# A change to a kernel

A Trainium2 kernel in raw Bass. Each change is traced through the code before it is run; then its result is given, and at the end why.

## The inputs

From the reference program:

~~~python
kernel_name = 'mk_flamingo_gated_d4_seqx_r4_a23e6f'
~~~

The reference program's inputs, by name, type and shape:

~~~text
x: float32 [8, 256, 256]
ctx_1024: float32 [8, 256, 256]
mask_BxS2_bf1: bool [8, 256]
g_xattn: float32 [4]
g_ffn: float32 [4]
L0_ffn_w_gate: float32 [704, 256]
L0_ffn_w_up: float32 [704, 256]
L0_ffn_w_down: float32 [256, 704]
L1_xattn_Wq: float32 [256, 1024]
L1_xattn_Wk: float32 [256, 1024]
L1_xattn_Wv: float32 [256, 1024]
L1_xattn_Wo: float32 [1024, 256]
L1_xattn_bo: float32 [256]
L1_ffn_gate_W: float32 [8, 256]
L1_ffn_w1_e: float32 [8, 256, 1024]
L1_ffn_w3_e: float32 [8, 256, 1024]
L1_ffn_w2_e: float32 [8, 1024, 256]
L1_ffn_w1_s: float32 [8, 256, 128]
L1_ffn_w3_s: float32 [8, 256, 128]
L1_ffn_w2_s: float32 [8, 128, 256]
L2_xattn_W_out: float32 [256, 256]
L2_xattn_b_out: float32 [256]
L2_ffn_w_gate: float32 [768, 256]
L2_ffn_w_up: float32 [768, 256]
L2_ffn_w_down: float32 [256, 768]
L3_ffn_w_gate: float32 [1024, 256]
L3_ffn_w_up: float32 [1024, 256]
L3_ffn_w_down: float32 [256, 1024]
~~~

## The kernel

This version passes the check below. Parts that the changes do not touch are left out, as marked.

~~~python
from contextlib import ExitStack
import concourse.bass as bass
from concourse import mybir
P = 128
F32 = mybir.dt.float32
F32R = mybir.dt.float32r
BF16 = mybir.dt.bfloat16
U32 = mybir.dt.uint32
I32 = mybir.dt.int32
I16 = mybir.dt.int16
U16 = mybir.dt.uint16
U8 = mybir.dt.uint8
# ... lines 13 to 16 left out
TILES = B * S // P
# ... lines 18 to 22 left out
class Chain:
    def __init__(self, sem, per):
        self.sem, self.per = sem, per
    def turn(self, eng, n):
        self.eng, self.n, self.j = eng, n, 0
        return self
    def link(self, ins):
        ins.then_inc(self.sem, 1)
        self.j += 1
        assert self.j <= self.per
        self.eng.wait_ge(self.sem, self.n * self.per + self.j)
# ... lines 34 to 38 left out
    def sem(self, name):
        return self.ctx.enter_context(self.nc.semaphore(name))
# ... lines 41 to 63 left out
    def sem(self, name):
        self.sems.append(self.nc.alloc_semaphore(f"{self.name}_{name}"))
        return self.sems[-1]
# ... lines 67 to 80 left out
def schedule(eng, n, steps):
    most = max(lag for lag, _ in steps)
    def turn(u, par):
        for lag, step in steps:
# ... lines 85 to 100 left out
class Norm:
    def __init__(self, core, st, slots=2):
        self.core, self.nc, self.slots = core, core.nc, slots
# ... lines 104 to 147 left out
    def vector_apply(self, dve, t, par):
        dve.wait_ge(self.rstd_ready, t + 1)
        self.nc.vector.tensor_scalar(self.core.xn[:, t, :], self.core.x[:, t, :], self.mv[:, par, 0:1],
# ... lines 151 to 192 left out
        before = [b + c for b, c in zip(self.base, self.count)]
# ... lines 194 to 208 left out
        core.c_list = nc.dram_tensor("turned_context", [B, P, KD, S], F32, kind="Internal").ap()
        self.c_list = core.c_list
        st = Stage(nc, ctx, "kv")
# ... lines 212 to 282 left out
def stage_fast_attention(nc, core, ins):
# ... lines 284 to 286 left out
    with ExitStack() as ctx:
        first = Norm(core, Stage(nc, ctx, "load"), 4)
        st = Stage(nc, ctx, "fa")
# ... lines 290 to 323 left out
        def _(pe):
# ... lines 325 to 333 left out
            def score(b):
# ... lines 335 to 337 left out
                for ct in range(KD):
                    for h in range(2):
                        last = nc.tensor.matmul(ps_s[:, b % 2, ct, :], core.xn[:, 2 * b + h, ct * P:(ct + 1) * P],
# ... lines 341 to 469 left out
    def __init__(self, nc, st, name, width, once=False):
# ... lines 471 to 530 left out
        st = Stage(nc, ctx, "f4n")
# ... lines 532 to 548 left out
def stage_fp4_ffn(nc, core, ins):
# ... lines 550 to 555 left out
    with ExitStack() as outer:
# ... lines 557 to 561 left out
        with ExitStack() as ctx:
# ... lines 563 to 587 left out
            def _(dve):
# ... lines 589 to 626 left out
                for n in range(2):
                    quant_x.find_max(dve, n, core.xn[:, n, :])
# ... lines 629 to 631 left out
                    quant_x.divide(dve, n, core.xn[:, n, :])
# ... lines 633 to 687 left out
        with ExitStack() as ctx:
# ... lines 689 to 828 left out
            def _(dve):
# ... lines 830 to 839 left out
                quant.find_max(dve, 2, core.xn[:, 2, :])
# ... lines 841 to 843 left out
                quant.divide(dve, 2, core.xn[:, 2, :])
# ... lines 845 to 848 left out
                for t in range(TILES):
# ... lines 850 to 852 left out
                    if more:
                        quant.find_max(dve, n, core.xn[:, n, :])
# ... lines 855 to 865 left out
                    if more:
                        quant.divide(dve, n, core.xn[:, n, :])
# ... lines 868 to 892 left out
def stage_cross_attention(nc, core, ins):
# ... lines 894 to 900 left out
    with ExitStack() as ctx:
        st = Stage(nc, ctx, "ca")
# ... lines 903 to 923 left out
        def walk(scores, fill, turn, weigh):
            fill(0, "x", 0)
            fill(0, "q", 0)
            def between(b, slot):
# ... lines 928 to 930 left out
                if b + 1 < B:
                    if slot == 0:
                        fill(b + 1, "x", 0)
                    elif slot in (3, 5, 8, 10):
                        fill(b + 1, "q", (3, 5, 8, 10).index(slot))
                if b >= 1:
                    if slot in (6, 9):
                        fill(b - 1, "o", slot // 9)
                    elif slot == 11:
# ... lines 940 to 969 left out
        def _(pe):
            wm, wt = Walk(main, pe), Walk(turned, pe)
            xT_bank, q_bank, eT_bank = {}, {}, {}
            def fill(b, kind, n):
# ... lines 974 to 976 left out
                if kind == "x":
                    ps, filled, xT_bank[b] = wm.fill()
                    for kt in range(KD):
                        for h in range(2):
                            last = nc.tensor.transpose(ps[:, (2 * kt + h) * P:(2 * kt + h + 1) * P],
                                                       core.xn[:, 2 * b + h, kt * P:(kt + 1) * P], core.ident[:, :])
                elif kind == "q":
# ... lines 984 to 1083 left out
        def _(dve):
# ... lines 1085 to 1090 left out
            def fill(b, kind, n):
# ... lines 1092 to 1094 left out
                elif kind == "o":
# ... lines 1096 to 1136 left out
                b, p = divmod(g, PAIRS)
                dve.wait_ge(av_done, g + 1)
                nc.vector.tensor_copy(aoT[:, b % 2, p, :], ps_av[g % 2][:, 0:S]).then_inc(ao_ready, 1)
            def first_scores(g):
                scores(g)
                if g == 1:
                    normalise(0)
            walk(first_scores, fill, turn, weigh)
        @block.gpsimd
        def _(pool):
            pool.wait_ge(bias_ready, 1)
            with pool.Fori(0, TILES) as t:
                nc.gpsimd.tensor_tensor(core.x[:, t, :], core.x[:, t, :], bias[:, :], ALU.add).then_inc(bias_added, 1)
            norm.gpsimd_all(pool)
class NextWeights:
    def __init__(self, nc, core, ins, ctx):
        st = Stage(nc, ctx, "nw")
        int_ff, bit_ff = ins["L2_ffn_w_gate"].shape[0], ins["L3_ffn_w_gate"].shape[0]
        self.int_wT, self.int_wdT = st.sb("int_wT", [P, 2, KD, int_ff]), st.sb("int_wdT", [P, int_ff // P, D])
        self.bit_wT = st.sb("bit_wT", [P, 2, KD, bit_ff], BF16)
        self.bit_wdT = st.sb("bit_wdT", [P, bit_ff // P, D], BF16)
        self.bit_scale = st.sb("bit_scale", [P, 3])
        self.x_max = st.sb("x_max", [P, TILES])
        self.local_const, self.local_in = st.sem("local_const"), st.sem("local_in")
class LocalParts:
    DH, RT = 16, 4
    def __init__(self, nc, core, ins, ctx):
        self.nc, self.ins, self.core = nc, ins, core
        st = Stage(nc, ctx, "lp")
        self.const, self.loaded = core.next_weights.local_const, core.next_weights.local_in
        self.wo, self.bias = st.sb("wo", [P, KD, D]), st.sb("bias", [P, D])
        self.ident16 = st.sb("ident16", [P, P], BF16)
        self.masks = st.sb("masks", [P, 2, 4, P], BF16)
        self.own = st.sb("own", [P, 2])
        self.ones = st.sb("ones", [P, 2, 2, self.DH])
    def load(self, sp):
        sp.dma_start(self.wo[:, :, :], self.ins["L2_xattn_W_out"].rearrange("(r p) k -> p r k", p=P)
                     ).then_inc(self.loaded, 16)
        sp.dma_start(self.bias[:, :], self.ins["L2_xattn_b_out"].partition_broadcast(P)).then_inc(self.loaded, 16)
    def gpsimd_constants(self, pool):
        nc, const, RT, DH, W = self.nc, self.const, self.RT, self.DH, 64
        R = P // RT
        own, ones, masks = self.own, self.ones, self.masks
        nc.gpsimd.memset(own[:, :], 1.0).then_inc(const, 1)
        nc.gpsimd.memset(ones[:, :, :, :], 0.0).then_inc(const, 1)
        nc.gpsimd.memset(masks[:, :, :, :], 0.0).then_inc(const, 1)
        pool.wait_ge(const, 3)
        for h in range(2):
            nc.gpsimd.memset(ones[:, h, h, :], 1.0).then_inc(const, 1)
        for r in range(RT):
            part = own[R * r:R * (r + 1), :]
            nc.gpsimd.affine_select(out=part, in_=part, compare_op=ALU.is_ge, fill=0.0, base=0,
                                    pattern=[[-DH, 2]], channel_multiplier=1).then_inc(const, 1)
            pool.wait_ge(const, 6 + 2 * r)
            nc.gpsimd.affine_select(out=part, in_=part, compare_op=ALU.is_ge, fill=0.0, base=DH - 1,
                                    pattern=[[DH, 2]], channel_multiplier=-1).then_inc(const, 1)
        for h in range(2):
            pool.wait_ge(const, 13 + h)
            half = masks[h * W:(h + 1) * W, :, :, :]
            nc.gpsimd.affine_select(out=half, in_=half, compare_op=ALU.is_ge, fill=NEG, base=W,
                                    pattern=[[0, 2], [0, 4], [-1, P]], channel_multiplier=1).then_inc(const, 1)
        pool.wait_ge(const, 15)
        nc.gpsimd.memset(masks[:, 0, 0:KD, 0:W], NEG).then_inc(const, 1)
        nc.gpsimd.tensor_copy(self.ident16[:, :], self.core.ident[:, :]).then_inc(const, 1)
    def wait_constants(self, eng):
        eng.wait_ge(self.const, 17)
def stage_moe(nc, core, ins):
    E = ins["L1_ffn_gate_W"].shape[0]
    F = ins["L1_ffn_w1_e"].shape[2]
    TOP = 2
    NS = ins["L1_ffn_w1_s"].shape[0]
    ALPHA = 0.5
    FT = F // P
    FH = FT // 2
    EARLY = 9
    LATE = TILES - EARLY
    ADDED = (2, 3, 3, 3, 2, 2, 1)
    next_w = core.next_weights
    BLOCK, WMAX = 32, 7.0
    INT_FT = next_w.int_wdT.shape[1]
# ... lines 1217 to 1222 stand in the diff
    y_list = nc.dram_tensor("moe_y_list", [ROWS, D], F32, kind="Internal").ap()
    with ExitStack() as ctx:
        st = Stage(nc, ctx, "me")
        norm = Norm(core, st)
        slot = st.sb("slot", [P, TILES, TOP], U32)
        gate = st.sb("gate", [P, TILES, TOP])
        shared_gate = st.sb("shared_gate", [P, 1])
        table = st.sb("table", [1, E + 1], I32)
        gw = st.sb("gw", [E, D])
        gwT = st.sb("gwT", [P, KD, E])
        xT = st.sb("xT", [P, KD, TILES * P])
        zeros = st.sb("zeros", [P, D])
        logits, shifted = st.sb("logits", [P, TILES, E]), st.sb("shifted", [P, TILES, E])
        top_logit = st.sb("top_logit", [P, TILES])
        ex, total, rtotal = st.sb("ex", [P, TILES, E]), st.sb("total", [P, TILES]), st.sb("rtotal", [P, TILES])
        prob = st.sb("prob", [P, TILES, E])
        best, where = st.sb("best", [P, TILES, 8]), st.sb("where", [P, TILES, 8], U32)
        expert = st.sb("expert", [P, TILES, TOP])
        iota_i, iota_e = st.sb("iota_i", [P, E], I32), st.sb("iota_e", [P, E])
        chosen = st.sb("chosen", [P, TOP, TILES, E])
        both = st.sb("both", [P, TILES, E], BF16)
        before = st.sb("before", [P, P], BF16)
        ones = st.sb("ones", [P, P], BF16)
        ranks, sums = st.sb("ranks", [P, TILES, E]), st.sb("tile_sums", [P, TILES, E])
        scan = st.sb("scan", [P, 5, TILES, E])
        tiles = st.sb("tiles", [P, 4, E])
        starts = st.sb("starts", [P, 5, E + 1])
        place = st.sb("place", [P, 3, TILES, E])
        picked, slot_f = st.sb("chosen_place", [P, TOP, TILES, E]), st.sb("slot_f", [P, TILES, TOP])
        rows = st.sb("rows", [P, BUFS, TOP, D])
        w13s, w2s = st.sb("w13s", [P, 2, KD, F]), st.sb("w2s", [P, FT, D])
        w13, w2 = st.sb("w13", [P, 2, 2, KD, F]), st.sb("w2", [P, 2, FT, D])
        x_tile, x_turned = st.sb("x_tile", [P, D]), st.sb("x_turned", [P, KD, P])
        sg, h = st.sb("sg", [P, 2, FH * P]), st.sb("h", [P, 2, FH, P])
        y = st.sb("y", [P, D])
        pieces = [w13[:, 1, 0, :, :].rearrange("p k f -> p (k f)"), w13[:, 1, 1, :, :].rearrange("p k f -> p (k f)"),
                  w2[:, 1, :, :].rearrange("p k d -> p (k d)")]
        int_w = [piece[:, 0:INT_N] for piece in pieces]
        amax, ws, wr = (st.sb(n, [P, NB]) for n in ("amax", "ws", "wr"))
        ps_g, ps_u = ([st.ps(f"ps_{n}{c}", [P, 512]) for c in range(2)] for n in "gu")
        ps_x, ps_y, ps_l, ps_r = (st.ps(n, [P, 512]) for n in ("ps_x", "ps_y", "ps_l", "ps_r"))
        gw_in, ws_in, w_in = st.sem("gw_in"), st.sem("ws_in"), [st.sem(f"w_in{j}") for j in range(2)]
        const, cleared = st.sem("const"), st.sem("cleared")
        gw_ps, gw_ready, turned, xT_ready = (st.sem(n) for n in ("gw_ps", "gw_ready", "turned", "xT_ready"))
        logits_ps, shifted_ready, exp_done = (st.sem(n) for n in ("logits_ps", "shifted_ready", "exp_done"))
        both_ready, counts_ps, slots_ready = (st.sem(n) for n in ("both_ready", "counts_ps", "slots_ready"))
        scattered, steps = st.sem("scattered"), Chain(st.sem("steps"), 200)
        x_in, x_ps, x_ready = st.sem("x_in"), st.sem("x_ps"), st.sem("x_ready")
        gate_ps, up_ps, silu_done, y_ps, y_read = (st.sem(n) for n in ("gate_ps", "up_ps", "silu_done", "y_ps", "y_read"))
        h_ready = [st.sem(f"h_ready{c}") for c in range(2)]
        late_gate_ps, late_up_ps, late_silu, late_y_ps, late_y_read = (st.sem(n) for n in (
            "late_gate_ps", "late_up_ps", "late_silu", "late_y_ps", "late_y_read"))
        late_h = [st.sem(f"late_h{c}") for c in range(2)]
        int_in, int_ready = [st.sem(f"int_in{w}") for w in range(3)], st.sem("int_ready")
        next_ps, next_copied = st.sem("next_ps"), st.sem("next_copied")
        y_out, listed_out = st.sem("y_out"), st.sem("listed_out")
        rows_in, adds, x_done = [st.sem(f"rows_in{j}") for j in range(BUFS)], Chain(st.sem("adds"), 1), st.sem("x_done")
        block = ctx.enter_context(nc.Block())
        def int_parts(w):
            if w < 2:
                return [([int_w[w][:, n * D + kt * P:n * D + (kt + 1) * P] for n in range(r0, r0 + 3)],
                         next_w.int_wT[:, w, kt, r0 * P:(r0 + 3) * P])
                        for kt in range(KD) for r0 in range(0, INT_FT, 3)]
            ff = INT_FT * P
            return [([int_w[2][:, n * ff + kt * P:n * ff + (kt + 1) * P] for n in range(2)],
                     next_w.int_wdT[:, kt, :]) for kt in range(INT_FT)]
        next_banks = (ps_l, ps_x)
        sizes = [len(int_parts(w)) for w in range(3)]
        first_part = [sum(sizes[:w]) for w in range(4)]
        def bound(eng, e):
            return eng.value_load(table[0:1, bass.ds(e, 1)], min_val=0 if eng in (nc.sync, nc.tensor) else 1,
                                  max_val=LAST)
        @block.sync
        def _(sp):
            def weights(e, buf):
                sp.dma_start(w13[:, buf, 0, :, :], ins["L1_ffn_w1_e"].rearrange("e (k p) f -> p e k f", p=P)[:, e, :, :]
                             ).then_inc(w_in[buf], 16)
                sp.dma_start(w13[:, buf, 1, :, :], ins["L1_ffn_w3_e"].rearrange("e (k p) f -> p e k f", p=P)[:, e, :, :]
                             ).then_inc(w_in[buf], 16)
                sp.dma_start(w2[:, buf, :, :], ins["L1_ffn_w2_e"].rearrange("e (k p) d -> p e k d", p=P)[:, e, :, :]
                             ).then_inc(w_in[buf], 16)
            x_tiles = x_list.rearrange("(t p) d -> p t d", p=P)
            def load_x(k):
                sp.dma_start(x_tile[:, :], x_tiles[:, k, :]).then_inc(x_in, 16)
            def segment(e, e_next):
                lo, hi = bound(sp, e), bound(sp, e + 1)
                behind = nc.s_assert_within(lo + 1, 1, LAST)
                sp.wait_ge(x_ps, behind)
                load_x(behind)
                if e_next is not None:
                    sp.wait_ge(y_ps, lo + EARLY)
                    weights(*e_next)
                with sp.Fori(behind, hi) as k:
                    sp.wait_ge(x_ps, k + 1)
                    load_x(k + 1)
            sp.dma_start(gw[:, :], ins["L1_ffn_gate_W"]).then_inc(gw_in, 16)
            for n, shared in enumerate(("L1_ffn_w1_s", "L1_ffn_w3_s")):
                for k in range(KD):
                    sp.dma_start(w13s[:, n, k, :].rearrange("p (n f) -> p n f", n=NS),
                                 ins[shared].rearrange("n (k p) f -> p k n f", p=P)[:, k, :, :]).then_inc(ws_in, 16)
            sp.dma_start(w2s[:, :, :], ins["L1_ffn_w2_s"].rearrange("n f d -> f n d")).then_inc(ws_in, 16)
            sp.wait_ge(const, 1)
            sp.dma_start(x_list.rearrange("(t p) d -> p t d", p=P),
                         zeros[:, :].unsqueeze(1).broadcast_to([P, LAST + 1, D])).then_inc(cleared, 16)
            sp.dma_start(y_list[TOP * TILES * P:ROWS, :].rearrange("(t p) d -> p t d", p=P),
                         zeros[:, :].unsqueeze(1).broadcast_to([P, E + 1, D])).then_inc(cleared, 16)
            for w, name in enumerate(("L2_ffn_w_gate", "L2_ffn_w_up", "L2_ffn_w_down")):
                sp.dma_start(int_w[w].rearrange("p (n k) -> p n k", k=ins[name].shape[1]),
                             ins[name].rearrange("(n p) k -> p n k", p=P)).then_inc(int_in[w], 16)
            weights(0, 0)
            core.local.load(sp)
            sp.wait_ge(next_ps, first_part[3])
            weights(1, 1)
            sp.wait_ge(slots_ready, 1)
            sp.wait_ge(scattered, 16 * TILES * TOP)
            load_x(0)
            segment(0, None)
            with sp.Fori(0, E // 2 - 1) as i:
                segment(2 * i + 1, (2 * i + 2, 0))
                segment(2 * i + 2, (2 * i + 3, 1))
            segment(E - 1, None)
            sp.wait_ge(cleared, 32)
        @block.tensor
        def _(pe):
            def gate_up(c, w, x, done):
                for n, ps in ((0, ps_g[c]), (1, ps_u[c])):
                    for j in range(FH):
                        f = (c * FH + j) * P
                        for kt in range(KD):
                            last = nc.tensor.matmul(ps[:, j * P:(j + 1) * P], w[:, n, kt, f:f + P], x[:, kt, :],
                                                    start=(kt == 0), stop=(kt == KD - 1))
                    last.then_inc(done[n], 1)
            def down(c, w):
                for j in range(FH):
                    f = c * FH + j
                    last = nc.tensor.matmul(ps_y[:, 0:D], h[:, c, j, :], w[:, f, :], start=(f == 0), stop=(f == FT - 1))
                return last
            def turn_x(k):
                pe.wait_ge(x_in, 16 * (k + 1))
                for kt in range(KD):
                    last = nc.tensor.transpose(ps_x[:, kt * P:(kt + 1) * P], x_tile[:, kt * P:(kt + 1) * P],
                                               core.ident[:, :])
                last.then_inc(x_ps, 1)
            def early(t):
                for c in range(2):
                    if t >= 1:
                        pe.wait_ge(h_ready[c], t)
                    gate_up(c, w13s, xT[:, :, t * P:(t + 1) * P], (gate_ps, up_ps))
                if t >= 1:
                    pe.wait_ge(y_read, t)
                pe.wait_ge(h_ready[0], t + 1)
                down(0, w2s)
                pe.wait_ge(h_ready[1], t + 1)
                down(1, w2s).then_inc(y_ps, 1)
            def listed(k, buf):
                pe.wait_ge(x_ready, k + 1)
                for c in range(2):
                    pe.wait_ge(h_ready[c], k + EARLY)
                    gate_up(c, w13[:, buf, :, :, :], x_turned, (gate_ps, up_ps))
                pe.wait_ge(y_read, k + EARLY)
                pe.wait_ge(h_ready[0], k + (EARLY + 1))
                down(0, w2[:, buf, :, :])
                turn_x(k + 1)
                pe.wait_ge(h_ready[1], k + (EARLY + 1))
                down(1, w2[:, buf, :, :]).then_inc(y_ps, 1)
            def late(i):
                for c in range(2):
                    if i >= 1:
                        pe.wait_ge(late_h[c], i)
                    t = EARLY + i
                    gate_up(c, w13s, xT[:, :, t * P:(t + 1) * P], (late_gate_ps, late_up_ps))
                if i >= 1:
                    pe.wait_ge(late_y_read, i)
                pe.wait_ge(late_h[0], i + 1)
                down(0, w2s)
                pe.wait_ge(late_h[1], i + 1)
                down(1, w2s).then_inc(late_y_ps, 1)
            def segment(e, buf, arrived):
                lo, hi = bound(pe, e), bound(pe, e + 1)
                with pe.Fori(lo, hi) as k:
                    pe.wait_ge(w_in[buf], arrived)
                    listed(k, buf)
            def turn_int(w):
                pe.wait_ge(int_ready, w + 1)
                for g, (blocks, _) in enumerate(int_parts(w), first_part[w]):
                    if g >= 2:
                        pe.wait_ge(next_copied, g - 1)
                    for j, src in enumerate(blocks):
                        last = nc.tensor.transpose(next_banks[g % 2][:, j * P:(j + 1) * P], src, core.ident[:, :])
                    last.then_inc(next_ps, 1)
            banks = (ps_g[0], ps_g[1], ps_u[0], ps_u[1])
            for n in range(TILES // 2):
                if n >= 4:
                    pe.wait_ge(xT_ready, n - 3)
                for kt in range(KD):
                    for m in range(2):
                        last = nc.tensor.transpose(banks[n % 4][:, (2 * kt + m) * P:(2 * kt + m + 1) * P],
                                                   core.xn[:, 2 * n + m, kt * P:(kt + 1) * P], core.ident[:, :])
# ... lines 1421 to 1508 left out
        def _(dve):
# ... lines 1510 to 1533 left out
            def add_rows(t):
# ... lines 1535 to 1537 left out
                dve.wait_ge(rows_in[t % BUFS], 16 * TOP * (t // BUFS + 1))
# ... lines 1539 to 1545 left out
            link = steps.turn(dve, 0).link
# ... lines 1547 to 1575 left out
            def choose_experts():
# ... lines 1577 to 1586 left out
                link(nc.vector.tensor_scalar(gate[:, :, :], best[:, :, 0:TOP], core.tg[:, 5:6], 1.0 - ALPHA,
                                             ALU.mult, ALU.mult))
                link(nc.vector.tensor_copy(expert[:, :, :], where[:, :, 0:TOP]))
                for j in range(TOP):
# ... lines 1591 to 1593 left out
                                        ).then_inc(both_ready, 1)
            def scan_counts():
                dve.wait_ge(counts_ps, 1)
                link(nc.vector.tensor_copy(ranks[:, :, :].rearrange("p t e -> p (t e)"), ps_r[:, 0:TILES * E]))
                link(nc.vector.tensor_copy(sums[:, :, :].rearrange("p t e -> p (t e)"), ps_r[:, TILES * E:2 * TILES * E]))
                link(nc.vector.tensor_copy(scan[:, 0, :, :], sums[:, :, :]))
                for k in range(4):
                    d = 1 << k
                    link(nc.vector.tensor_copy(scan[:, k + 1, 0:d, :], scan[:, k, 0:d, :]))
                    link(nc.vector.tensor_tensor(scan[:, k + 1, d:TILES, :], scan[:, k, d:TILES, :],
                                                 scan[:, k, 0:TILES - d, :], ALU.add))
            def place_tokens():
                counts = scan[:, 4, TILES - 1, :]
                link(nc.vector.tensor_scalar(tiles[:, 0, :], counts, 1.0 / P, (P - 1) / (2.0 * P), ALU.mult, ALU.add))
                link(nc.vector.tensor_scalar(tiles[:, 1, :], tiles[:, 0, :], MAGIC, None, ALU.add))
                link(nc.vector.tensor_scalar(tiles[:, 2, :], tiles[:, 1, :], MAGIC, 1.0, ALU.subtract, ALU.max))
                link(nc.vector.memset(starts[:, 0, 0:1], 0.0))
                link(nc.vector.tensor_copy(starts[:, 0, 1:E + 1], tiles[:, 2, :]))
                for k in range(4):
                    d = 1 << k
                    link(nc.vector.tensor_copy(starts[:, k + 1, 0:d], starts[:, k, 0:d]))
                    link(nc.vector.tensor_tensor(starts[:, k + 1, d:E + 1], starts[:, k, d:E + 1],
                                                 starts[:, k, 0:E + 1 - d], ALU.add))
                first = starts[:, 4, :]
                link(nc.vector.tensor_copy(table[:, :], first[0:1, :]))
                link(nc.vector.tensor_tensor(place[:, 0, :, :], scan[:, 4, :, :], sums[:, :, :], ALU.subtract))
                link(nc.vector.tensor_tensor(place[:, 1, :, :], place[:, 0, :, :], ranks[:, :, :], ALU.add))
                link(nc.vector.scalar_tensor_tensor(place[:, 2, :, :], first[:, 0:E].unsqueeze(1).broadcast_to([P, TILES, E]),
                                                    float(P), place[:, 1, :, :], ALU.mult, ALU.add))
                for j in range(TOP):
                    link(nc.vector.tensor_tensor(picked[:, j, :, :], chosen[:, j, :, :], place[:, 2, :, :], ALU.mult))
                    link(nc.vector.tensor_reduce(slot_f[:, :, j], picked[:, j, :, :], AX.X, ALU.add))
                nc.vector.tensor_copy(slot[:, :, :], slot_f[:, :, :]).then_inc(slots_ready, 1)
            shift_logits()
            early(0)
            choose_experts()
            early(1)
            early(2)
            scan_counts()
            early(3)
            place_tokens()
            def divide_and_round(w):
                int_divide(w)
                int_round(w)
            int_max(0)
            early(4, lambda: int_scale(0), lambda: divide_and_round(0))
            int_multiply(0)
            int_max(1)
            early(5, lambda: int_scale(1), lambda: divide_and_round(1))
            int_multiply(1)
            int_max(2)
            early(6, lambda: int_scale(2), lambda: divide_and_round(2))
            int_multiply(2)
            early(7)
            early(8)
            end = bound(dve, E)
            listed(0)
            with dve.Fori(1, end) as k:
                listed(k)
            core.vector_wait(dve, y_out, 16 * end)
            core.vector_inc(listed_out)
            t = 0
            for i in range(LATE):
                for c in range(2):
                    multiply(c, 2 * i + c + 1, late_silu, late_up_ps, late_h)
                add_shared(EARLY + i, late_y_ps, i + 1, late_y_read)
                for _ in range(ADDED[i]):
                    add_rows(t)
                    t += 1
            norm.vector_apply(dve, TILES - 1, (TILES - 1) % 2)
        @block.gpsimd
        def _(pool):
            nc.gpsimd.memset(zeros[:, :], 0.0).then_inc(const, 1)
            nc.gpsimd.memset(ones[:, :], 1.0).then_inc(const, 1)
            nc.gpsimd.memset(before[:, :], 0.0).then_inc(const, 1)
            nc.gpsimd.iota(iota_i[:, :], pattern=[[1, E]], base=0, channel_multiplier=0).then_inc(const, 1)
            pool.wait_ge(const, 4)
            nc.gpsimd.affine_select(out=before[:, :], in_=before[:, :], compare_op=ALU.is_ge, fill=1.0,
                                    base=0, pattern=[[-1, P]], channel_multiplier=1).then_inc(const, 1)
            core.local.gpsimd_constants(pool)
# ... lines 1674 to 1679 stand in the diff
                        in_=core.xn[:, t, :], in_offset=None).then_inc(scattered, 16)
            pool.wait_ge(scattered, 16 * TILES * TOP)
            pool.wait_ge(listed_out, 1)
            for t in range(TILES):
# ... lines 1684 to 1689 stand in the diff
                        in_offset=bass.IndirectOffsetOnAxis(ap=slot[:, t, j:j + 1], axis=0)
                    ).then_inc(rows_in[t % BUFS], 16)
            for t in range(TILES - BUFS, TILES):
                norm.gpsimd_rstd(pool, t, t % 2)
                if t == TILES - 4:
                    pool.drain()
def stage_local_attention(nc, core, ins):
    HEADS, W = 16, 64
    DH = D // HEADS
    PAIRS = HEADS // 2
    RT = 4
    R = P // RT
    NU = 2
    UNITS = S // W
    STEPS = NU * B
    SCALE = DH ** -0.5
    tg = core.tg[:, 2:3]
    with ExitStack() as ctx:
        st = Stage(nc, ctx, "la")
        norm = Norm(core, st)
        lp = core.local
        wo, bias, ident16, masks, own, ones = lp.wo, lp.bias, lp.ident16, lp.masks, lp.own, lp.ones
        woT = st.sb("woT", [P, KD, D])
        xT = st.sb("xT", [P, 2, KD, S])
        qd = st.sb("qd", [P, 2, KD, NU, 2 * W])
        kT = st.sb("kT", [P, 2, KD, W + S])
        vn = st.sb("vn", [P, 2, UNITS, D])
        vz = st.sb("vz", [P, 2, UNITS, PAIRS, 4, DH])
        mx = st.sb("mx", [P, 2, RT, 4])
        e, eT = st.sb("e", [P, 2, RT, 4, P]), st.sb("eT", [P, 2, RT, 4, P])
        rsum = st.sb("rsum", [P, NU * KD * W])
        aoT = st.sb("aoT", [P, 2, KD, S])
        scores, turned, av, misc = Banks(st, "scores", RT), Banks(st, "turned", 2), Banks(st, "av", 1), Banks(st, "misc", 1)
        k_edge, vn_edge, vz_clear = st.sem("k_edge"), st.sem("vn_edge"), st.sem("vz_clear")
        bias_ready, bias_added = st.sem("bias_ready"), st.sem("bias_added")
        k_in, vn_in = [[st.sem(f"{n}{j}") for j in range(2)] for n in ("k_in", "vn_in")]
        q_half, q_ready, vz_ready = st.sem("q_half"), st.sem("q_ready"), st.sem("vz_ready")
        max_done = st.sem("max_done")
        recip, x_done = st.sem("recip"), st.sem("x_done")
        block = ctx.enter_context(nc.Block())
        SETS = (range(0, RT // 2), range(RT // 2, RT))
        def walk(prep_x, weights, score, turn, weigh, final, finish):
            prep_x(0)
            weights()
            score(0, 0)
            for n in range(STEPS + 1):
                b, u = divmod(n, NU)
                if n < STEPS:
                    score(n, 1)
                    turn(n, 0)
                if n + 1 < STEPS:
                    score(n + 1, 0)
                if u == 0 and b + 1 < B:
                    prep_x(b + 1)
                if n >= 1:
                    weigh(n - 1)
                if n < STEPS:
                    turn(n, 1)
                if u == 1 and b >= 1:
                    final(b - 1)
                if u == 0 and b >= 2:
                    finish(b - 2)
            final(B - 1)
            finish(B - 1)
        def nothing(*_):
            pass
        @block.sync
        def _(sp):
            ctx_d = ins["ctx_1024"]
            def load(b):
                if b >= 2:
                    sp.wait_ge(scores.filled[RT - 1], NU * (b - 1))
                sp.dma_start(kT[:, b % 2, :, W:W + S], core.c_list[b, :, :, :]).then_inc(k_in[b % 2], 16)
                if b == 0:
                    sp.wait_ge(vn_edge, 1)
                elif b >= 2:
                    sp.wait_ge(vz_ready, b - 1)
                sp.dma_start(vn[W:P, b % 2, 0, :], ctx_d[b, 0:W, :]).then_inc(vn_in[b % 2], 16)
                for nb in range(1, UNITS):
                    sp.dma_start(vn[:, b % 2, nb, :], ctx_d[b, W * (nb - 1):W * (nb + 1), :]).then_inc(vn_in[b % 2], 16)
# ... lines 1770 to 1772 left out
        def _(pe):
# ... lines 1774 to 1783 left out
            def prep(b):
                ps, filled, _ = wm.fill()
                for kt in range(KD):
                    for h in range(2):
                        last = nc.tensor.transpose(ps[:, kt * S + h * P:kt * S + (h + 1) * P],
                                                   core.xn[:, 2 * b + h, kt * P:(kt + 1) * P], core.ident[:, :])
                last.then_inc(filled, 1)
            def score(n, half):
                b, u = divmod(n, NU)
                pe.wait_ge(q_ready, n + 1)
                if n == 0 and half == 0:
                    lp.wait_constants(pe)
                    pe.wait_ge(k_edge, 1)
                if u == 0 and half == 0:
                    pe.wait_ge(k_in[b % 2], 16 * (b // 2 + 1))
                banks = [(r, ws.fill()) for r in SETS[half]]
# ... lines 1800 to 1811 left out
            def turn(n, half):
                for r in SETS[half]:
# ... lines 1814 to 1848 left out
        def _(act):
# ... lines 1850 to 1860 left out
            def exponents(n, half):
                for r in SETS[half]:
# ... lines 1863 to 1867 left out
            def turn(n, half):
                if half == 0 and n >= 2:
                    act.wait_ge(av.filled[0], n - 1)
                for r in SETS[half]:
# ... lines 1872 to 1891 left out
        def _(dve):
# ... lines 1893 to 1898 left out
            def score(n, half):
                for r in SETS[half]:
# ... lines 1901 to 1903 left out
            def weigh(n):
                b, u = divmod(n, NU)
                ps, empty = wa.drain()
                half = NU * KD * W
                nc.vector.reciprocal(rsum[:, :], ps[:, half:2 * half]).then_inc(recip, 1)
                dve.wait_ge(recip, n + 1)
                nc.vector.tensor_tensor(
                    aoT[:, b % 2, :, P * u:P * (u + 1)].rearrange("p k (n q) -> p n k q", n=NU),
                    ps[:, 0:half].rearrange("p (n k q) -> p n k q", n=NU, k=KD),
# ... lines 1913 to 1921 left out
            def finish(b):
                for h in range(2):
                    norm.vector_apply(dve, 2 * b + h, h)
                for t in (2 * b, 2 * b + 1):
                    dve.wait_ge(norm.done, t + 1)
                    nc.vector.tensor_reduce(core.next_weights.x_max[:, t:t + 1], core.xn[:, t, :], AX.X, ALU.max,
# ... lines 1928 to 1930 left out
        def _(pool):
# ... lines 1932 to 1965 left out
            def score(n, half):
                if n % NU == 0 and half == 0:
# ... lines 1968 to 1987 left out
def int_gate_first(nc, core, ins, wT, scal, magic, gate, up, tern):
# ... lines 1989 to 1998 left out
    with ExitStack() as ctx:
        st = Stage(nc, ctx, "ig")
# ... lines 2001 to 2012 left out
        xT = core.xn
# ... lines 2014 to 2021 left out
        summed, reduced, clipped, bits = st.sem("summed"), st.sem("reduced"), st.sem("clipped"), Chain(st.sem("bits"), 8)
# ... lines 2023 to 2027 left out
        ends = Chain(st.sem("ends"), 20)
# ... lines 2029 to 2155 left out
        def _(dve):
# ... lines 2157 to 2167 left out
            def quant(t):
                nc.vector.tensor_scalar(xr[:, t % 2, :], core.xn[:, t, :], scal[:, 1:2], MAGIC, ALU.mult, ALU.add
# ... lines 2170 to 2287 left out
        st = Stage(nc, ctx, "id")
# ... lines 2289 to 2374 left out
def scan_products(nc, core, ins, gd, band, p0, gm, gb, first_in, LR, TB, TG):
    NG = S // TG
    RING = B
    with ExitStack() as ctx:
        st = Stage(nc, ctx, "sp")
# ... lines 2380 to 2415 left out
        def _(pe):
            def turn(b):
                if b >= 2:
                    pe.wait_ge(xT_ready, b - 1)
                for kt in range(KD):
                    for h in range(2):
                        last = nc.tensor.transpose(ps_x[:, b % 2, kt, h * P:(h + 1) * P],
                                                   core.xn[:, 2 * b + h, kt * P:(kt + 1) * P], core.ident[:, :])
# ... lines 2424 to 2473 left out
def scan_steps(nc, core, gd, band, p0, gm, gb, first_in, y_all, LR, TB, TG):
# ... lines 2475 to 2480 left out
    with ExitStack() as ctx:
        st = Stage(nc, ctx, "ss")
# ... lines 2483 to 2637 left out
        def _(pe):
# ... lines 2639 to 2661 left out
            for m in range(SENT):
# ... lines 2663 to 2679 left out
                elif g != 2 and share:
# ... lines 2681 to 2697 left out
def stage_tail(nc, core, ins, y_all):
# ... lines 2699 to 2705 left out
    with ExitStack() as ctx:
        st = Stage(nc, ctx, "bt")
# ... lines 2708 to 2749 left out
        def _(pe):
            def turn_y(t):
                b, half = divmod(t, 2)
# ... lines 2753 to 2756 left out
                for h in range(KD):
                    last = nc.tensor.transpose(ps_yo[:, h * P:(h + 1) * P],
                                               y_all[:, h, b, half * P:(half + 1) * P], core.ident[:, :])
# ... lines 2760 to 2810 left out
        def _(act):
            nc.scalar.preload_act_table(ACT.Silu)
            act.wait_ge(const, 5)
            def scale_x(t):
# ... lines 2815 to 2818 left out
                nc.scalar.activation(xa[:, t % 2, :], core.xn[:, t, :], ACT.Identity, scale=x127[:, t:t + 1],
# ... lines 2820 to 2857 left out
        def _(dve):
# ... lines 2859 to 2870 left out
            def x_range(t):
                dve.wait_ge(norm.done, t + 1)
                nc.vector.tensor_reduce(xmax[:, t:t + 1], core.xn[:, t, :], AX.X, ALU.max, apply_absolute_value=True
# ... lines 2874 to 2951 left out
def build(nc, ins, out):
    with ExitStack() as ctx:
        core = Core(nc, ctx)
        core.out = out
        core.x = core.sb("x_res", [P, TILES, D])
        core.xn = core.sb("x_norm", [P, TILES, D])
        core.ident = core.sb("ident", [P, P])
        core.minus_half = core.sb("minus_half", [P, 1])
        core.eps = core.sb("eps", [P, 1])
        core.carrier = core.sb("carrier", [P, CARRIERS])
        core.tg = core.sb("tanh_g", [P, 8])
# ... lines 2963 to 2998 left out
~~~

## The check

Each version is built for the chip and then run in the instruction-level simulator with its race detector on. The run must end, and the outputs must be finite and agree with the reference within bounds. A version can fail by a data race, a semaphore race, a deadlock, NaN or inf, wrong values, a read of memory that it has not written, or a refusal by the build. The simulator fills memory that was never written with NaN and refuses most reads of bytes that still belong to an earlier tile.

## Change 1, to the kernel above

~~~diff
--- before.py
+++ after.py
@@ -1217,6 +1217,7 @@
     INT_N = INT_FT * D
     NB = INT_N // BLOCK
     BUFS = 6
+    AHEAD = 2
     LAST = TOP * TILES + E
     ROWS = (LAST + 1) * P
     x_list = nc.dram_tensor("moe_x_list", [ROWS, D], F32, kind="Internal").ap()
@@ -1674,6 +1675,8 @@
             pool.wait_ge(cleared, 32)
             pool.wait_ge(slots_ready, 1)
             for t in range(TILES):
+                if t >= AHEAD:
+                    pool.wait_ge(scattered, 16 * TOP * (t - AHEAD + 1))
                 for j in range(TOP):
                     nc.gpsimd.indirect_dma_start(
                         out=x_list, out_offset=bass.IndirectOffsetOnAxis(ap=slot[:, t, j:j + 1], axis=0),
@@ -1684,6 +1687,8 @@
                 if t >= BUFS:
                     norm.gpsimd_rstd(pool, t - BUFS, (t - BUFS) % 2)
                     pool.wait_ge(x_done, t - BUFS + 1)
+                elif t >= AHEAD:
+                    pool.wait_ge(rows_in[t - AHEAD], 16 * TOP)
                 for j in range(TOP):
                     nc.gpsimd.indirect_dma_start(
                         out=rows[:, t % BUFS, j, :], out_offset=None, in_=y_list,
~~~

### Trace

1. The diff, hunk by hunk.
 - Hunk 1 adds `AHEAD = 2`, a Python constant. It takes no memory.
 - Hunk 2, in the pool block's scatter loop into `x_list`, adds for t >= 2 `pool.wait_ge(scattered, 16 * TOP * (t - AHEAD + 1))`. It touches the semaphore `scattered`.
 - Hunk 3, in the gather loop into `rows`, adds a branch for 2 <= t < 6: `pool.wait_ge(rows_in[t - AHEAD], 16 * TOP)`. It touches `rows_in[0]` to `rows_in[3]`.

2. Constants. `TOP = 2` and `BUFS = 6`. `ADDED` sums to 16 and drives `add_rows(t)` over the tiles; its seven entries match `LATE = TILES - EARLY` with `EARLY = 9`, so TILES is 16. `scattered` therefore receives 32 DMA increments of 16, or 512 in all, which agrees with `pool.wait_ge(scattered, 16 * TILES * TOP)`.

3. Can either new wait hang? At t=2 the scatter loop has issued four DMAs (t=0 and t=1, two each), which together will bring 64, and the wait asks for 32. At t=8 it has issued 16 DMAs, 256 in total, and asks for 224. At t=15 it has issued 30, 480 in total, and asks for 448. The amount requested is always already issued, and those DMAs depend on nothing later on pool. The wait cannot block for ever.

4. Gather waits by hand.
 - t=2 waits for `rows_in[0] >= 32`. Two DMAs of tile 0 were issued on that semaphore, so 32 is their complete total. t=3, 4 and 5 do the same on indices 1, 2 and 3.
 - The next user of `rows_in[0]` is t=6, which is issued later in pool's program order and after the t=2 wait has passed. No other increment can contribute to that 32.
 - The branch is `elif` under `t >= BUFS`, so the old path for t >= 6 is untouched. The index t - 2 never exceeds 3, within the six entries.
 
 Each wait here takes the whole of what was issued on its semaphore, so its meaning is definite.

5. Does the scatter wait have the same property? The producer is `.then_inc(scattered, 16)` on every indirect DMA, and all tiles use one semaphore. At t=2, tile 0's DMAs (32) and tile 1's DMAs (32) may all be in flight, because no wait stands between t=0 and t=1. The value 32 is half of the 64 outstanding.

6. Is there an order that makes the first 32 belong to tile 0? All four DMAs go out on the pool queue, but issue order is not completion order. The Trainium skill's DMA page says a SWDGE transfer's increment of 16 is posted by 16 engines that finish independently. It also says that with two DMAs in flight on one semaphore, an intermediate threshold can be met by the later one's early completions. For example, tile 0's two DMAs could have given 10 + 12 and tile 1's 6 + 4, totalling 32 with neither tile 0 transfer finished. Different sets of increments can meet the wait.

7. Does something else close it? Before the loop stand `pool.wait_ge(cleared, 32)` and `pool.wait_ge(slots_ready, 1)`, and neither concerns `scattered`. Within the loop the only other wait is the new one. At t=3 it asks for 64; six DMAs, 96, are then issued, so the threshold again falls among outstanding increments. The same holds up to t=15, with 448 of 480. No line gives each tile its own semaphore, in contrast to `rows_in[t % BUFS]`. The older waits on `scattered`, on sync and on pool, ask for 512, the full sum, and are definite.

8. Does the ambiguous wait damage data? It guards no buffer: `slot` and `core.xn` are only read by the scatters, and the consumers still wait for 512. Values would stay right, so no F, E or G follows from it. The fault is in the wait itself, which the check's race detector judges as a semaphore race irrespective of the data.

9. Remaining places. No tile is added, so space does not change. No operand is new, and `wait_ge` on pool is already used on these semaphores. In the gather loop pool's later `norm.gpsimd_rstd` calls keep their order. Nothing more is found there.

10. Weighing. The gather waits should hold, since each asks for all increments issued on its slot's semaphore. The scatter wait at t=2 takes 32 out of 64 outstanding on one shared semaphore, with no completion order between DMAs. It is present on every schedule of the code, and nothing precedes it as a fault. The forecast is a reported semaphore race at the first `scattered` wait. What remains uncertain is whether the detector treats pool-queue DMAs as ordered.

Verdict before the run: it fails with a semaphore race (chance of passing: 10 in 100).

### Result

The version failed with a semaphore race.

~~~text
SemaphoreRace: Pool (I-9436) waits for semaphore $123 me_scattered >= 32, which can be met by Pool (I-9424) (incremented it to 16), Pool (I-9427) (incremented it to 32) and also by Pool (I-9430) (incremented it to 48), Pool (I-9433) (incremented it to 64): on hardware the wait may pass after either.
~~~

## Trying a fix

Steps 5 to 7 found it. Pool's wait I-9436 for 32 is the added line at t=2; I-9424 and I-9427 are tile 0's scatters, I-9430 and I-9433 tile 1's. One repair is a count exhausting its semaphore: one `scattered` semaphore per tile slot.

~~~diff
--- before.py
+++ after.py
@@ -1268,5 +1268,5 @@
         logits_ps, shifted_ready, exp_done = (st.sem(n) for n in ("logits_ps", "shifted_ready", "exp_done"))
         both_ready, counts_ps, slots_ready = (st.sem(n) for n in ("both_ready", "counts_ps", "slots_ready"))
-        scattered, steps = st.sem("scattered"), Chain(st.sem("steps"), 200)
+        scattered, steps = [st.sem(f"scattered{j}") for j in range(AHEAD)], Chain(st.sem("steps"), 200)
         x_in, x_ps, x_ready = st.sem("x_in"), st.sem("x_ps"), st.sem("x_ready")
         gate_ps, up_ps, silu_done, y_ps, y_read = (st.sem(n) for n in ("gate_ps", "up_ps", "silu_done", "y_ps", "y_read"))
@@ -1336,5 +1336,6 @@
             weights(1, 1)
             sp.wait_ge(slots_ready, 1)
-            sp.wait_ge(scattered, 16 * TILES * TOP)
+            for landed in scattered:
+                sp.wait_ge(landed, 16 * TOP * TILES // AHEAD)
             load_x(0)
             segment(0, None)
@@ -1677,10 +1678,11 @@
             for t in range(TILES):
                 if t >= AHEAD:
-                    pool.wait_ge(scattered, 16 * TOP * (t - AHEAD + 1))
+                    pool.wait_ge(scattered[t % AHEAD], 16 * TOP * (t // AHEAD))
                 for j in range(TOP):
                     nc.gpsimd.indirect_dma_start(
                         out=x_list, out_offset=bass.IndirectOffsetOnAxis(ap=slot[:, t, j:j + 1], axis=0),
-                        in_=core.xn[:, t, :], in_offset=None).then_inc(scattered, 16)
-            pool.wait_ge(scattered, 16 * TILES * TOP)
+                        in_=core.xn[:, t, :], in_offset=None).then_inc(scattered[t % AHEAD], 16)
+            for landed in scattered:
+                pool.wait_ge(landed, 16 * TOP * TILES // AHEAD)
             pool.wait_ge(listed_out, 1)
             for t in range(TILES):
~~~

At tile t the slot's semaphore has been given exactly 32 * (t // 2), all of which the wait takes; its next increments follow that wait. Tile 1's scatters no longer count towards tile 0. Both final waits take 256 per semaphore, the full 512 together. One semaphore more is needed, and a left-out line naming `scattered` would break; step 7 lists only the sync and pool waits. The gather waits already have this form, so a pass is likely. Chance of passing: 92 in 100.

The patched version passed the check.

The run confirms the patch: it cures the ambiguous `scattered` waits and keeps the two-tile pacing; the patched version was not run on a chip. It costs one more semaphore and gives up no part of the change. The pass also shows that no left-out line blocked turning `scattered` into a list. The `rows_in` waits passed along with it but were not tested alone, and no further place to mend shows. A count that exhausts its semaphore is one repair and not the only one: ordering tile 1's scatters after the completion of tile 0's would also make the wait at t=2 definite, though it would give up having two tiles in flight.

## Why change 1 failed

A wait for at least a count that is a sum of whole increments is definite when each increment it did not count is ordered after the wait, or after the increments that it counted. Tile 1's scatters were ordered after neither. The Trainium skill's DMA page gives the hardware reason: the engines finish independently. Before the change the printed waits on `scattered` asked only for 512, which leaves no increment uncounted.

On a chip the wait could really pass early, but by the printed code only pacing suffers: the original kernel scatters without it, and the failing version's consumers still wait for 512. Harm to values is therefore not expected (not run).

The trace in hindsight. The trace's forecast of a semaphore race was right. Steps 5 and 6 decided it and hold: step 5 set the threshold against the outstanding total, and step 6 supplied the completion rule. Step 10's doubt, whether the checker orders DMAs of the Pool queue, is settled: that order does not make this wait definite. The added `rows_in` waits of step 4 stand unchanged in the patched version, which passed. Step 8's view that values stay right was not tested, since the failing version was stopped by the race. Step 9 is wrong in one detail that did not affect the forecast: before the change the Pool block waits on `scattered` but on none of `rows_in`, whose printed wait is the one in the vector engine's `add_rows`.

To carry over. When a change adds a mid-stream wait on a DMA semaphore, look for increments on it that the threshold leaves out. Each of them must be ordered after the wait, or after the increments that the wait counts. Where one is ordered after neither, add that order or use one semaphore for each slot in flight.
